# A change to a kernel

A Trainium2 kernel in raw Bass. Each change is traced through the code before it is run; then its result is given, and at the end why.

## The inputs

From the reference program:

~~~python
kernel_name = 'mk_gnn_preln_d1_gnn_r8_b86b4c'
_drawn_inputs = setup_inputs
def setup_inputs(seed: int=0):
    np.random.seed(seed)
    _w = jnp.asarray
    def _rec_inputs():
        import jax
        import jax.numpy as jnp
        _gk = jax.random.key(seed)
        x = -0.000202 + 1 * jax.random.normal(jax.random.fold_in(_gk, 1), (12500, 64), jnp.float32)
        src = jax.random.randint(jax.random.fold_in(_gk, 2), (400000,), 0, 12500, jnp.int32)
        dst = jax.random.randint(jax.random.fold_in(_gk, 3), (400000,), 0, 12500, jnp.int32)
        _o = jnp.argsort(dst, stable=True)
        src = src[_o]
        dst = dst[_o]
        return (x, src, dst)
    x, src, dst = _rec_inputs()
    def _L0_gnn_setup():
        import jax, jax.numpy as jnp
        import numpy as np
        N = 12500
        E = 150000
        D = 64
        L = 3
        key = jax.random.key(seed)
        ks = jax.random.split(key, 8)
        s = 1.0 / np.float32(np.sqrt(D))
        x = jax.random.normal(ks[0], (N, D), jnp.float32)
        edge_index = jax.random.randint(ks[1], (2, E), 0, N, dtype=jnp.int32)
        W1 = jax.random.normal(ks[2], (L, D, D), jnp.float32) * s
        b1 = jnp.zeros((L, D), jnp.float32)
        W2 = jax.random.normal(ks[3], (L, D, D), jnp.float32) * s
        b2 = jnp.zeros((L, D), jnp.float32)
        Wf = jax.random.normal(ks[4], (D, D), jnp.float32) * s
        bf = jnp.zeros((D,), jnp.float32)
        return {'x': x, 'edge_index': edge_index, 'W1': W1, 'b1': b1, 'W2': W2, 'b2': b2, 'Wf': Wf, 'bf': bf}
    _L0_gnn_all = _L0_gnn_setup()
    _L0_gnn_in = {k: v for k, v in _L0_gnn_all.items() if k in ('W1', 'b1', 'W2', 'b2', 'Wf', 'bf')}
    del _L0_gnn_all
    return {'x': x, 'src': src, 'dst': dst, 'L0_gnn_W1': _L0_gnn_in['W1'], 'L0_gnn_b1': _L0_gnn_in['b1'], 'L0_gnn_W2': _L0_gnn_in['W2'], 'L0_gnn_b2': _L0_gnn_in['b2'], 'L0_gnn_Wf': _L0_gnn_in['Wf'], 'L0_gnn_bf': _L0_gnn_in['bf']}
def setup_inputs(seed=0):
    import zlib
    import numpy as np
    out = dict(_drawn_inputs(seed))
    spreads = {'L0_gnn_b1': (0.0, 0.1), 'L0_gnn_b2': (0.0, 0.1), 'L0_gnn_bf': (0.0, 2.0)}
    factors = {'x': 119.276}
    for name, (base, spread) in spreads.items():
        noise = np.random.default_rng([zlib.crc32(name.encode()), seed]).standard_normal(out[name].shape)
        drawn = base * np.exp(spread * noise) if base else spread * noise
        out[name] = jnp.asarray(drawn.astype(out[name].dtype))
    for name, factor in factors.items():
        out[name] = (out[name] * factor).astype(out[name].dtype)
    return out
~~~

## The kernel

This version passes the check below. Parts that the changes do not touch are left out, as marked.

~~~python
from contextlib import ExitStack
import numpy as np
import concourse.bass as bass
from concourse import mybir
from concourse.alu_op_type import AluOpType as ALU
F32, F16, F8 = mybir.dt.float32, mybir.dt.float16, mybir.dt.float8e4
I32, U16, U8 = mybir.dt.int32, mybir.dt.uint16, mybir.dt.uint8
ACT = mybir.ActivationFunctionType
AX = mybir.AxisListType
ds = bass.ds
P = 128
N, D, L, E = 12500, 64, 3, 400000
KT = -(-N // P)
NP = KT * P
TAIL = N - (KT - 1) * P
HALF = NP // 2
HALF_T = KT // 2
REST = (N - (HALF_T - 1) * 2 * P) // 2
HROWS = 2
HI = 32
# ... lines 21 to 29 stand in the diff
FAN = EC // GRAN
LAST_START = (E - WIN) // GRAN
KG = 7
GROUPS = WT // KG
KINDS = 3
RK_UNIT = 16.0
COUNT_UNIT = 2.0 ** -9
WEIGHT_UNIT = 2.0 ** -6
# ... lines 38 to 43 left out
QW = P // QN
# ... lines 45 to 47 left out
COLS = 2 * WORDS + 1
PSLOTS = 2
LAG = 2
WR = 6
NB = 448
SBB = 4
SBC = NB * SBB
SBH = SBC // 2
SBT = SBC // P
SB = NP // SBC
CK = 7
CH = KT // CK
RING = 4
ROUND = 2
# ... lines 62 to 66 left out
MB = 4
BLOCKS = -(-HALF_T // MB)
# ... lines 69 to 73 left out
SCALED = 2.0 ** 10
# ... lines 75 to 81 stand in the diff
        def sb(name, shape, dt):
            return ctx.enter_context(nc.sbuf_tensor(name, shape, dt))
# ... lines 84 to 88 left out
        edges_dram = scratch("edges_dram", (E * 2,), I32)
        h0_dram = scratch("h0_dram", (NP, D), F32)
# ... lines 91 to 94 left out
        hT = sb("hT", [P, HALF], F32)
        msg = sb("msg", [P, KT, D], F32)
# ... lines 97 to 100 left out
        W1b = sb("W1b", [P, L, P], F32)
        W2b = sb("W2b", [P, L, P], F32)
        Wfb = sb("Wfb", [P, P], F32)
        b1s = sb("b1s", [P, L], F32)
# ... lines 105 to 107 left out
        ident = sb("ident", [P, P], F32)
        ident16 = sb("ident16", [P, P], F16)
        ones = sb("ones", [P, P], F32)
        row_iota = sb("row_iota", [P, P], F16)
        word_iota = sb("word_iota", [P, WORDS], F16)
        node_less = sb("node_less", [P, WT], F32)
        row_base = sb("row_base", [P, WT], F32)
# ... lines 115 to 121 left out
        good = sb("good", [P, 4], F32)
        fits = sb("fits", [P, L, 2], F32)
# ... lines 124 to 129 stand in the diff
        arena = sb("arena", [P, ARENA], U8)
        def view(at, shape, dt, rows=P):
            size = {F32: 4, I32: 4, F16: 2, U16: 2, U8: 1}[dt]
            n = size * int(np.prod(shape))
            assert at % 4 == 0 and at + n <= ARENA
            v = arena[0:rows, at:at + n].bitcast(dt)
            if len(shape) == 2:
                v = v.rearrange("p (a b) -> p a b", a=shape[0])
            if len(shape) == 3:
                v = v.rearrange("p (a b c) -> p a b c", a=shape[0], b=shape[1])
# ... lines 140 to 158 stand in the diff
        hot_c, at = view(at, [SLOTS, HW, CPITCH], F16)
        stage, at = view(at, [2, HBYTES // 2], U16)
        ctile, build_end = view(at, [2, HBYTES], U8)
        acc_high, at = view(build_end, [SB, 2, NB], F32)
        ring0, at = view(at, [RING0, CK * SBH], U8)
# ... lines 164 to 171 stand in the diff
        U, at = view(at, [SBH], F32)
        hN, at = view(at, [SBH], F32)
        V, at = view(at, [SBH], F32)
        x_t, at = view(at, [SBT, D], F32)
        out_t, at = view(at, [SBT, D], F32)
        ring_last, at = view(at, [CK * SBH], U8)
# ... lines 178 to 183 left out
        tile_h, at = view(0, [D], F32)
        tile_agg, at = view(at, [D], F32)
        tile_x, at = view(at, [D], F32)
        tile_z, at = view(at, [D], F32)
        tile_hn, at = view(at, [D], F32)
        tile_m, at = view(at, [D], F32)
        zT_g, at = view(at, [P], F32, D)
        uT_g, at = view(at, [P], F32, D)
        hT_g, at = view(at, [P], F32, D)
        vT_g, at = view(at, [P], F32, D)
        e_dst, at = view(at, [1], I32)
        e_src, at = view(at, [1], I32)
        e_to, at = view(at, [1], I32)
        e_srcf, at = view(at, [1], F32)
        e_seen, at = view(at, [1], F32)
        e_msg, at = view(at, [D], F32)
        e_agg, at = view(at, [D], F32)
        e_diag, at = view(at, [P], F32)
        e_same, at = view(at, [P], F32)
        e_before, at = view(at, [P], F32)
# ... lines 204 to 212 stand in the diff
                        "counts_stored_0", "counts_stored_1",
            "hidden0_done", "hidden0_kept", "message0_done", "message_kept",
# ... lines 215 to 222 left out
            "dst_loaded", "src_loaded", "messages", "sums", "vector", "tensor", "added")} for l in range(L)]
# ... lines 224 to 228 left out
        def link(ins, eng):
            chain[0] += 1
            ins.then_inc(s["vector_chain"], 1)
            eng.wait_ge(s["vector_chain"], chain[0])
        passed = {e: sem(f"waits_passed_{e}") for e in ("sync", "scalar", "tensor", "gpsimd")}
        def wait_alone(eng, semaphore, value):
            eng.wait_ge(semaphore, value)
            if not isinstance(value, int):
                eng.sem_inc(passed[{"SP": "sync", "Activation": "scalar", "PE": "tensor", "Pool": "gpsimd"}[eng.engine.name]], 1)
        TILE_SIGNALS = {"tensor": [3] + [6] * (L - 1) + [4], "scalar": [2] + [4] * (L - 1) + [3],
# ... lines 239 to 245 stand in the diff
            return t * each[l + 1] + KT * sum(each[:l + 1])
# ... lines 247 to 258 left out
        stacked_h0 = parts[:].rearrange("p k c -> p (k c)").bitcast(F32).rearrange("p (k w d) -> p k w d", w=2, d=D)
        key_bank = ps[:, 3, :].bitcast(F16)[:, 0:KINDS * P].rearrange("p (j c) -> p j c", j=KINDS)
# ... lines 261 to 266 stand in the diff
            return UNITS * ROUND + g * CH
        TAIL_UNITS = UNITS - FUSED
# ... lines 269 to 275 stand in the diff
        def _(sp):
            def edge_rows(a):
# ... lines 278 to 288 stand in the diff
            for r in (slice(0, D), slice(D, P)):
# ... lines 290 to 292 left out
            sp.wait_ge(s["blocks_cleared"], 3)
            for to, frm in weights:
                if to.ndim == 3 and to.shape[0] == P and frm.ndim == 2:
# ... lines 296 to 308 stand in the diff
                for d in range(2):
# ... lines 310 to 338 left out
            def load_stretch(sbase, l):
                g = sbase + (l - 1) * SB
                for c in range(CH):
                    if c >= RING:
                        wait_alone(sp, s["counts_unpacked"], chunks_before(g) + c - RING + 1)
                    elif not isinstance(g, int):
                        before = max(k for k in range(CH) if k % RING == c % RING)
                        wait_alone(sp, s["counts_unpacked"], chunks_before(g) + before + 1 - CH)
                    elif g:
                        before = max(k for k in range(CH) if k % RING == c % RING)
                        sp.wait_ge(s["counts_unpacked"], chunks_before(g) + before + 1 - CH)
                    elif c < RING0:
                        before = max(n for n in range(ROUND * UNITS) if n % RING0 == c)
# ... lines 352 to 385 stand in the diff
                sp.dma_start(tile_h, (h0_dram if l <= 0 else h_dram)[rows, :]).then_inc(gs["loaded"], 16)
                if l >= 0:
                    sp.dma_start(tile_agg, agg_dram[rows, :]).then_inc(gs["loaded"], 16)
                if l == L - 1:
                    sp.dma_start(tile_x[0:n], x[ds(i * P, n), :]).then_inc(gs["loaded"], 16)
# ... lines 391 to 400 left out
            def edges(l):
# ... lines 402 to 405 left out
                with sp.Fori(0, EDGE_CHUNKS) as c:
                    sp.dma_start(e_dst, dst[ds(c * P, P)].unsqueeze(1)).then_inc(es[l]["dst_loaded"], 16)
                    sp.dma_start(e_src, src[ds(c * P, P)].unsqueeze(1)).then_inc(es[l]["src_loaded"], 16)
                    wait_alone(sp, es[l]["added"], c * 16 + 16)
            general(sp, tile, edges)
        @block.gpsimd
# ... lines 412 to 430 stand in the diff
            nc.gpsimd.tensor_scalar(row_iota[:], row_iota[:], 1.0 / RK_UNIT, 0.0, ALU.mult, ALU.add).then_inc(
# ... lines 432 to 449 stand in the diff
                if t % KG == 0 or t < WR:
                    pool.wait_ge(s["starts_found"], t // KG + 1)
                if t >= WR:
                    pool.wait_ge(s["keys_turned"], t - WR + 1)
# ... lines 454 to 481 left out
            def edges(l):
# ... lines 483 to 485 left out
                with pool.Fori(0, EDGE_CHUNKS) as c:
# ... lines 487 to 493 left out
                    pool.indirect_dma_start(agg_dram, bass.IndirectOffsetOnAxis(ap=e_to, axis=0), e_agg, None,
                                            bounds_check=NP - 1, oob_is_err=False).then_inc(es[l]["added"], 16)
            general(pool, None, edges)
        @block.vector
# ... lines 498 to 545 stand in the diff
            link(v.tensor_tensor(tmp, tmp, var, ALU.mult), dve)
# ... lines 547 to 555 stand in the diff
                return v.tensor_tensor(out, numbers.rearrange("p (m two) -> p m two", two=2).unsqueeze(1).to_broadcast(shape),
# ... lines 557 to 616 left out
            def lower_parts(l, n):
                t = slice(n * CK, (n + 1) * CK)
                dve.wait_ge(s["scale_made"], l + 1)
                dve.wait_ge(s["upper_made"], l * CH + n + 1)
                v.scalar_tensor_tensor(parts[:, t, D:P], msg[:, t, :], scal[:, l, 5:6], parts[:, t, 0:D], ALU.mult,
                                       ALU.subtract).then_inc(s["parts_made"], 1)
# ... lines 623 to 663 left out
            def finish(l, i, w):
# ... lines 665 to 668 left out
                if l < L - 1:
                    to = halves[:, ds(i * 7 + first, n), :, :]
                    v.tensor_tensor(to, bank, b2row[:, l + 1:l + 2, :].unsqueeze(1).to_broadcast([P, n, 2, D]),
                                    ALU.add).then_inc(s["m_kept"], 1)
                    dve.wait_ge(s["m_kept"], g * 2 + w + 1)
                    v.tensor_reduce(peak[:, ds(i * 2 + w, 1)], to, AX.XYZ, ALU.max,
                                    apply_absolute_value=True).then_inc(s["peak_found"], 1)
# ... lines 676 to 686 stand in the diff
                first = before[0] < l
# ... lines 688 to 714 left out
            for k in range(BUILD * HG):
# ... lines 716 to 724 left out
                if h == 2 and u >= 0:
# ... lines 726 to 739 stand in the diff
            unpack_tail(ROUND * FUSED + 1)
# ... lines 741 to 776 left out
                dve.wait_ge(gs["loaded"], tiles_before("loaded", l, i) + TILE_SIGNALS["loaded"][l + 1])
# ... lines 778 to 792 left out
            def edges(l):
                with dve.Fori(0, EDGE_CHUNKS) as c:
# ... lines 795 to 810 left out
                    v.tensor_tensor(e_agg, e_agg, ps[:, 7, 0:D], ALU.add).then_inc(es[l]["vector"], 1)
            general(dve, tile, edges)
# ... lines 813 to 824 stand in the diff
                    act.wait_ge(s["fans_counted"], n - 1)
                for k in range(KG):
                    a.activation(sign_out[:, n % 2, k, :], fan(n)[:, k, 0:FAN], ACT.Sign, scale=-1.0,
# ... lines 828 to 835 stand in the diff
            a.activation(stat[:, 2, :], stat[:, 1, :], ACT.Sqrt).then_inc(s["root_made"], 1)
            def relate_rows(t):
# ... lines 838 to 844 stand in the diff
# ... lines 845 to 848 left out
# ... lines 849 to 858 stand in the diff
# ... lines 859 to 861 left out
                to = stage[:, h % 2, :].rearrange("p (m g two) -> p g m two", g=HI, two=2)[:, q % 2 * QW:(q % 2 + 1) * QW, :, :]
# ... lines 863 to 870 left out
            def upper_parts(l, n):
                t = slice(n * CK, (n + 1) * CK)
                if l == 1:
                    if n < CH - ROUND:
                        act.wait_ge(s["sums_done"], SBB * (FUSED + 1))
                    else:
                        act.wait_ge(s["sums_done"], SBB * UNITS)
                    act.wait_ge(s["m_kept"], 2 * (n // ROUND + 1))
                if l == 2:
                    last = SB - 1
                    if n < CH - 1:
                        act.wait_ge(s["counts_used"], used_before(last) + n + 1)
                    else:
                        act.wait_ge(s["sums_done"], (UNITS + SB) * SBB)
                    if n >= EARLY[l]:
                        act.wait_ge(s["m_kept"], 2 * l * SB)
                a.activation(parts[:, t, 0:D], msg[:, t, :], ACT.Copy, scale=scal[:, l, 5:6]).then_inc(s["upper_made"], 1)
            for k in range(BUILD * HG):
# ... lines 889 to 894 left out
# ... lines 895 to 914 stand in the diff
# ... lines 915 to 953 left out
            def tile(l, i):
# ... lines 955 to 963 left out
                if l < L - 1:
                    act.wait_ge(gs["tensor"], pe_before + (2 if l == -1 else 5))
                    a.activation(vT_g, ps[0:D, 4, 0:P], relu, bias=b1s[0:D, l + 1:l + 2]).then_inc(gs["scalar"], 1)
            general(act, tile, None)
# ... lines 968 to 973 stand in the diff
                if n >= 2:
                    pe.wait_ge(s["fans_counted"], n - 1)
# ... lines 976 to 981 left out
            def turn_keys(n):
                pe.wait_ge(windows_gathered[n % WR], 16 * (n // WR + 1))
                pe.wait_ge(s["rows_relative"], n + 1)
# ... lines 985 to 1005 stand in the diff
                for q in (2 * k, 2 * k + 1):
                    if q >= PSLOTS:
                        pe.wait_ge(s["batch_kept"], q - PSLOTS + 1)
                    for c in range(QW):
                        w = q % 2 * QW + c
                        last = t.matmul(product(q)[:, c, 0:COLS], hot_r[:, slot, w, :], hot_c8[:, slot, w, 0:COLS], start=True,
                                        stop=True)
# ... lines 1013 to 1019 stand in the diff
                if m:
                    pe.wait_ge(s["message_kept"], m)
                for c in range(min(MB, HALF_T - m * MB)):
                    last = t.matmul(ps[:, 2, c * P:(c + 1) * P], uS[:, c * P:(c + 1) * P], W2b[:, 0, :], start=True, stop=True)
                last.then_inc(s["message0_done"], 1)
# ... lines 1025 to 1033 left out
            def add_bank(u, b):
# ... lines 1035 to 1042 left out
                for c in range(ROUND):
                    pe.wait_ge(s["low_unpacked" if b < 2 else "counts_unpacked"], ROUND * u + c + 1)
                    last = multiply_chunk(u, c, b, b % 2, c == ROUND - 1)
                last.then_inc(s["sums_done"], 1)
            for k in range(BUILD * HG):
# ... lines 1048 to 1056 stand in the diff
                    add_bank(unit_of(j), h)
# ... lines 1058 to 1188 left out
~~~

## The check

Each version is built for the chip and then run in the instruction-level simulator with its race detector on. The run must end, and the outputs must be finite and agree with the reference within bounds. A version can fail by a data race, a semaphore race, a deadlock, NaN or inf, wrong values, a read of memory that it has not written, or a refusal by the build. The simulator fills memory that was never written with NaN and refuses most reads of bytes that still belong to an earlier tile.

## Change 1, to the kernel above

~~~diff
--- before.py
+++ after.py
@@ -21,9 +21,11 @@
 LP = 25
 HBYTES = LP * HI * 4
 ROWB = HROWS * HBYTES
-HSRC = 2 * HBYTES
 WIN = 128
 WT = NP // 2 // P
+EVENS = -(-WT // 2)
+def pair_at(place):
+    return 2 * place if place < EVENS else 2 * (place - EVENS) + 1
 GRAN = 16
 EP = 125
 EC = E // EP
@@ -75,7 +77,8 @@
 SCALED_LIMIT = 2.0 ** 15
 EPS = 1e-5
 LN_SUM_TO_MEAN = 1.0 / D
-CONSTANTS = 11
+CONSTANTS = 13
+X_PIECES = [(0, 3), (3, 4), (4, 7)]
 def gnn_kernel(nc, x, src, dst, W1, b1, W2, b2, Wf, bf, out):
     ctx = ExitStack()
     with ctx:
@@ -124,6 +127,7 @@
         good_i = sb("good_i", [1, 1], I32)
         row_edges = sb("row_edges", [P, BUILD * QN, QW], F16)
         key_now = sb("key_now", [P, 2, KINDS, P // 2, 2], F16)
+        keys_row = sb("keys_row", [P, 2, WIN], F16)
         rk_now = sb("rk_now", [P, WIN], F16)
         uS = sb("uS", [P, MB * P], F32)
         ARENA = 108032
@@ -140,19 +144,23 @@
             return v, at + n
         dst_t, at = view(0, [EC], I32, EP)
         src_t, at = view(at, [EC], I32, EP)
-        pk, at = view(at, [EC, 2], I32, EP)
+        pk, at = view(at, [FAN, 2 * GRAN], I32, EP)
         e1, at = view(at, [EC], I32, EP)
         e2, at = view(at, [EC], I32, EP)
-        e3, at = view(at, [EC], F32, EP)
+        shift, at = view(at, [EP], F32, EP)
+        firsts, at = view(at, [FAN], F32, EP)
         e4, at = view(at, [EC], I32, EP)
-        e5 = hT[0:EP, 0:EC]
-        pk_row = pk.bitcast(F32).rearrange("p (c f) -> p c f", f=2) if len(pk.shape) == 2 else pk.bitcast(F32)
-        pk_half = pk.rearrange("p c f -> p (c f)").bitcast(F16).rearrange("p (c f) -> p c f", f=4)
-        dst_before = msg[:].rearrange("p k d -> p (k d)").bitcast(I32)[0:EP, 0:EC]
+        e5 = hT[0:EP, 0:EC].bitcast(I32)
+        def by_units(a):
+            return a.rearrange("p (c g) -> p c g", g=GRAN)
+        pk_words = pk.rearrange("p c f -> p (c f)")
+        pk_row = pk_words.bitcast(F32).rearrange("p (c f) -> p c f", f=2 * GRAN)[:, :, 0:GRAN]
+        pk_half = pk_words.bitcast(F16).rearrange("p (c f) -> p c f", f=4 * GRAN)
+        pk_column, pk_weight = pk_half[:, :, 2 * GRAN:3 * GRAN], pk_half[:, :, 3 * GRAN:4 * GRAN]
         step = parts[:].rearrange("p k c -> p (k c)").bitcast(F32)
         scrap = row_edges[:].rearrange("p a b -> p (a b)")
         nodes = scrap.bitcast(F32)[0:EP, 0:KG * P]
-        tops = scrap.bitcast(F32)[0:EP, KG * P:KG * P + 1]
+        tops = firsts[:, 0:1]
         rises = scrap.bitcast(F32)[0:EP, KG * P + 2:KG * P + 2 + FAN + 1]
         sign_out = scrap[:, 2 * (KG * P + 4 + FAN + 1):][:, 0:2 * KG * FAN].rearrange("p (a k f) -> p a k f", a=2, k=KG)
         hot_r, at = view(0, [SLOTS, HW, P], F16)
@@ -164,8 +172,10 @@
         spread, at = view(at, [WIDE, 2, CK * SBH], U8)
         win, at = view(at, [WR, 2 * WIN], I32)
         assert at <= ARENA
-        win_row = win.rearrange("p t c -> p (t c)").bitcast(F32).rearrange("p (t c f) -> p t c f", c=WIN, f=2)
-        win_half = win.rearrange("p t c -> p (t c)").bitcast(F16).rearrange("p (t c f) -> p t c f", c=WIN, f=4)
+        win_words = win.rearrange("p t c -> p (t c)")
+        win_row = win_words.bitcast(F32).rearrange("p (t c f) -> p t c f", t=WR, f=2 * GRAN)[:, :, :, 0:GRAN]
+        win_half = win_words.bitcast(F16).rearrange("p (t c f) -> p t c f", t=WR, f=4 * GRAN)
+        win_keys = win_half[:, :, :, 2 * GRAN:4 * GRAN].rearrange("p t c (j g) -> p t j c g", j=2)
         hot_c8 = hot_c.rearrange("p h c w -> p (h c w)").bitcast(F8).rearrange(
             "p (h c b) -> p h c b", h=SLOTS, c=HW)
         zP, at = view(0, [SBC], F32)
@@ -204,9 +214,9 @@
         below, at = view(at, [P], F32)
         ps = ctx.enter_context(nc.psum_tensor("ps", [P, 8, 512], F32))
         s = {n: sem(n) for n in (
-            "dst_loaded", "src_loaded", "before_cleared", "before_loaded", "x_loaded", "weights_loaded", "blocks_cleared",
-            "constants_made", "x_padded", "tops_made", "rises_made", "steps_made", "fans_made", "fans_counted", "starts_found",
-            "low_bits_cut", "bits_scaled", "edges_packed", "edges_stored",
+            "dst_loaded", "src_loaded", "x_even_loaded", "x_odd_loaded", "weights_loaded", "blocks_cleared",
+            "constants_made", "x_padded", "shift_made", "firsts_made", "firsts_shifted", "rises_made", "steps_made", "fans_made", "fans_counted", "starts_found",
+            "columns_cut", "edges_packed", "edges_stored",
             "vector_chain", "variance_made", "root_made", "h0_made", "h0_stored", "h0_turned", "h0_kept",
             "x_centred", "squares_made", "rows_relative", "keys_turned", "keys_kept", "cols_made", "hots_made",
             "batch_multiplied", "batch_kept", "counts_turned",
@@ -239,7 +249,7 @@
                         "vector": [2] + [3] * (L - 1) + [3], "loaded": [16] + [32] * (L - 1) + [48],
                         "stored": [16] + [32] * (L - 1) + [16]}
         EDGE_CHUNKS = E // P
-        TURNS = -(-HALF_T // 4)
+        BOTH = (slice(0, 2 * EVENS), slice(2 * EVENS, KT))
         WEIGHT_LOADS = 16
         def tiles_before(kind, l, t):
             each = TILE_SIGNALS[kind]
@@ -261,6 +271,10 @@
         def product(quarter):
             bank = 4 + 2 * (quarter % PSLOTS)
             return ps[:, bank:bank + 2, :].rearrange("p two n -> p (two n)").rearrange("p (c n) -> p c n", n=PITCH)
+        SCALE_AT = 2 * BLOCKS + 2
+        def parts_at(k):
+            n = k - SCALE_AT if k <= SCALE_AT + 2 else (k - SCALE_AT + 2) // 2 if (k - SCALE_AT) % 2 == 0 else CH
+            return n - 1 if 1 <= n <= CH else None
         def unit_of(j):
             return j - AHEAD if j >= AHEAD else -1
         def chunks_before(g):
@@ -269,7 +283,7 @@
         def used_before(g):
             return TAIL_UNITS + g * (CH - 1)
         def fan(n):
-            return ps[:, n % 2 * 4:n % 2 * 4 + 4, :].rearrange("p b n -> p (b n)").rearrange(
+            return ps[:, (n + 1) % 2 * 4:(n + 1) % 2 * 4 + 4, :].rearrange("p b n -> p (b n)").rearrange(
                 "p (c n) -> p c n", n=256)[:, 0:KG, :]
         block = ctx.enter_context(nc.Block())
         @block.sync
@@ -278,11 +292,18 @@
                 return a.rearrange("(p c) -> p c", p=EP)
             for r in (slice(0, 112), slice(112, EP)):
                 sp.dma_start(dst_t[r], edge_rows(dst)[r]).then_inc(s["dst_loaded"], 16)
-            sp.wait_ge(s["before_cleared"], 1)
-            for a, b in ((0, 112), (112, EP - 1)):
-                sp.dma_start(dst_before[a + 1:b + 1], edge_rows(dst)[a:b]).then_inc(s["before_loaded"], 16)
             for r in (slice(0, 112), slice(112, EP)):
                 sp.dma_start(src_t[r], edge_rows(src)[r]).then_inc(s["src_loaded"], 16)
+            whole = (WT - 1) * 2 * P
+            def pairs(a, odd):
+                return a[0:whole, :].rearrange("(k two p w) d -> two p k (w d)", two=2, p=P, w=2)[odd]
+            def last_pair(a):
+                return a[whole:N, :].rearrange("(p w) d -> p (w d)", w=2)
+            msg_rows = msg[:].rearrange("p (k w) d -> p k (w d)", w=2)
+            sp.wait_ge(s["x_padded"], 1)
+            sp.dma_start(msg_rows[:, 0:EVENS - 1, :], pairs(x, 0)).then_inc(s["x_even_loaded"], 16)
+            sp.dma_start(msg_rows[0:REST, EVENS - 1, :], last_pair(x)).then_inc(s["x_even_loaded"], 16)
+            sp.dma_start(msg_rows[:, EVENS:WT, :], pairs(x, 1)).then_inc(s["x_odd_loaded"], 16)
             weights = [(W1s[0:D], W1.rearrange("l k m -> k l m")), (W1s[D:P], W1.rearrange("l k m -> k l m")),
                        (W2s[:], W2.rearrange("l k m -> k l m")), (Wfs[:], Wf),
                        (b2row[:], b2.rearrange("l d -> (l d)").partition_broadcast(P)), (bfrow[:], bf.partition_broadcast(P))]
@@ -296,13 +317,15 @@
                     to = to.rearrange("p l d -> p (l d)")
                 with nc.allow_non_contiguous_dma(reason="192 biases"):
                     sp.dma_start(to, frm).then_inc(s["weights_loaded"], 16)
-            sp.wait_ge(s["edges_packed"], 1)
+            sp.wait_ge(s["edges_packed"], 2)
             for r in (slice(0, 112), slice(112, EP)):
-                sp.dma_start(edges_dram.rearrange("(p c) -> p c", p=EP)[r], pk.rearrange("p c f -> p (c f)")[r]).then_inc(
-                    s["edges_stored"], 16)
+                sp.dma_start(edges_dram.rearrange("(p c) -> p c", p=EP)[r], pk_words[r]).then_inc(s["edges_stored"], 16)
             sp.wait_ge(s["h0_made"], 2)
-            sp.dma_start(h0_dram.rearrange("(k p w) d -> p k (w d)", p=P, w=2),
-                         stacked_h0.rearrange("p k w d -> p k (w d)")).then_inc(s["h0_stored"], 16)
+            h0_rows = stacked_h0.rearrange("p k w d -> p k (w d)")
+            sp.dma_start(pairs(h0_dram, 0), h0_rows[:, 0:EVENS - 1, :]).then_inc(s["h0_stored"], 16)
+            sp.dma_start(h0_dram[whole:NP, :].rearrange("(p w) d -> p (w d)", w=2), h0_rows[:, EVENS - 1, :]).then_inc(
+                s["h0_stored"], 16)
+            sp.dma_start(pairs(h0_dram, 1), h0_rows[:, EVENS:WT, :]).then_inc(s["h0_stored"], 16)
             def store_counts(k):
                 sp.wait_ge(s["counts_turned"], k + 1)
                 j, h = k // HG, k % HG
@@ -352,34 +375,37 @@
                         sp.wait_ge(s["counts_unpacked"], before + 1)
                     sp.dma_start(ring(c % RING).rearrange("p (k n) -> p k n", k=CK),
                                  counts_rows[c][:, :, ds(sbase * SBH, SBH)]).then_inc(counts_loaded[c % RING], 16)
-            def load_x(sbase):
-                sp.dma_start(x_t.rearrange("p (k w) d -> p k (w d)", w=2),
-                             x[ds((sbase - 1) * SBC, SBC), :].rearrange("(k p w) d -> p k (w d)", p=P, w=2)).then_inc(
-                    s["x_again"], 16)
-            for l in range(1, L):
-                load_stretch(0, l)
-                with sp.Fori(1, SB) as i:
-                    if l == L - 1:
-                        load_x(i)
-                    load_stretch(i, l)
-                    if l == L - 1:
-                        wait_alone(sp, s["out_made"], 2 * i)
-                        sp.dma_start(out[ds((i - 1) * SBC, SBC), :].rearrange("(k p w) d -> p k (w d)", p=P, w=2),
-                                     out_t.rearrange("p (k w) d -> p k (w d)", w=2)).then_inc(s["out_stored"], 16)
-            sp.wait_ge(s["out_made"], 2 * (SB - 1))
-            last = (SB - 1) * SBC
-            pieces = [(slice(0, 6), last, P), (slice(6, 7), (WT - 1) * 2 * P, REST)]
-            for k, at, n in pieces:
-                rows = (k.stop - k.start) * 2 * n
-                sp.dma_start(x_t.rearrange("p (k w) d -> p k (w d)", w=2)[0:n, k, :],
-                             x[at:at + rows, :].rearrange("(k p w) d -> p k (w d)", p=n, w=2)).then_inc(s["x_again"], 16)
-            sp.wait_ge(s["out_made"], 2 * SB)
-            for k, at, n in pieces:
-                rows = (k.stop - k.start) * 2 * n
-                sp.dma_start(out[at:at + rows, :].rearrange("(k p w) d -> p k (w d)", p=n, w=2),
-                             out_t.rearrange("p (k w) d -> p k (w d)", w=2)[0:n, k, :]).then_inc(s["out_stored"], 16)
-            sp.wait_ge(s["out_stored"], 16 * (SB - 1 + 2))
-            sp.wait_ge(s["h0_stored"], 16)
+            def stretch_rows(a, st, piece, mine):
+                lo, hi = X_PIECES[piece]
+                place = st * KG + lo
+                mine = mine.rearrange("p (k w) d -> p k (w d)", w=2)
+                if place <= EVENS - 1 < place + hi - lo:
+                    assert hi - lo == 1
+                    return last_pair(a), mine[0:REST, lo, :]
+                odd = int(place >= EVENS)
+                k = place - odd * EVENS
+                return pairs(a, odd)[:, k:k + hi - lo, :], mine[:, lo:hi, :]
+            def load_x(st):
+                for piece in range(len(X_PIECES)):
+                    frm, to = stretch_rows(x, st, piece, x_t)
+                    sp.dma_start(to, frm).then_inc(s["x_again"], 16)
+            def store_out(st):
+                sp.wait_ge(s["out_made"], 2 * (st + 1))
+                for piece in range(len(X_PIECES)):
+                    to, frm = stretch_rows(out, st, piece, out_t)
+                    sp.dma_start(to, frm).then_inc(s["out_stored"], 16)
+            load_stretch(0, 1)
+            with sp.Fori(1, SB) as i:
+                load_stretch(i, 1)
+            load_stretch(0, 2)
+            load_x(0)
+            for st in range(1, SB):
+                load_stretch(st, 2)
+                store_out(st - 1)
+                load_x(st)
+            store_out(SB - 1)
+            sp.wait_ge(s["out_stored"], 48 * SB)
+            sp.wait_ge(s["h0_stored"], 48)
             def tile(l, i):
                 rows = ds(i * P, P)
                 n = TAIL if isinstance(i, int) else P
@@ -412,19 +438,22 @@
         def _(pool):
             for blocks in (W1b, W2b, Wfb):
                 nc.gpsimd.memset(blocks[:], 0.0).then_inc(s["blocks_cleared"], 1)
-            nc.gpsimd.memset(dst_before[0:1], 0).then_inc(s["before_cleared"], 1)
+            nc.gpsimd.memset(msg[:, 2 * EVENS - 2:2 * EVENS, :], 0.0).then_inc(s["x_padded"], 1)
             nc.gpsimd.memset(ones[:], 1.0).then_inc(s["constants_made"], 1)
-            nc.gpsimd.iota(nodes, pattern=[[2 * P, KG], [2, P]], base=0, channel_multiplier=0,
+            pool.wait_ge(s["constants_made"], 1)
+            nc.gpsimd.affine_select(out=shift, in_=ones[0:EP, 0:EP], compare_op=ALU.is_equal, fill=0.0, base=1,
+                                    pattern=[[-1, EP]], channel_multiplier=1).then_inc(s["shift_made"], 1)
+            nc.gpsimd.iota(nodes, pattern=[[4 * P, KG], [2, P]], base=0, channel_multiplier=0,
                            allow_small_or_imprecise_dtypes=True).then_inc(s["constants_made"], 1)
-            nc.gpsimd.iota(node_less[:], pattern=[[2 * P, WT]], base=0, channel_multiplier=2,
-                           allow_small_or_imprecise_dtypes=True).then_inc(s["constants_made"], 1)
-            nc.gpsimd.iota(row_base[:], pattern=[[2 * P, WT]], base=0, channel_multiplier=2,
-                           allow_small_or_imprecise_dtypes=True).then_inc(s["constants_made"], 1)
+            for a in (node_less, row_base):
+                for to, count, base in ((a[:, 0:EVENS], EVENS, 0), (a[:, EVENS:WT], WT - EVENS, 2 * P)):
+                    nc.gpsimd.iota(to, pattern=[[4 * P, count]], base=base, channel_multiplier=2,
+                                   allow_small_or_imprecise_dtypes=True).then_inc(s["constants_made"], 1)
             nc.gpsimd.iota(row_iota[:], pattern=[[1, P]], base=0, channel_multiplier=0,
                            allow_small_or_imprecise_dtypes=True).then_inc(s["constants_made"], 1)
             nc.gpsimd.iota(word_iota[:], pattern=[[1, WORDS]], base=0, channel_multiplier=0,
                            allow_small_or_imprecise_dtypes=True).then_inc(s["constants_made"], 1)
-            pool.wait_ge(s["constants_made"], 6)
+            pool.wait_ge(s["constants_made"], 8)
             nc.gpsimd.tensor_scalar(node_less[:], node_less[:], 1.0, -0.5, ALU.mult, ALU.add).then_inc(s["constants_made"], 1)
             nc.gpsimd.tensor_scalar(row_base[:], row_base[:], -HI * HROWS / RK_UNIT, 0.0, ALU.mult, ALU.add).then_inc(
                 s["constants_made"], 1)
@@ -432,18 +461,10 @@
                 s["constants_made"], 1)
             nc.gpsimd.affine_select(out=ident[:], in_=ones[:], compare_op=ALU.is_equal, fill=0.0, base=0,
                                     pattern=[[-1, P]], channel_multiplier=1).then_inc(s["constants_made"], 1)
-            pool.wait_ge(s["constants_made"], 10)
+            pool.wait_ge(s["constants_made"], 12)
             nc.gpsimd.tensor_copy(ident16[:], ident[:]).then_inc(s["constants_made"], 1)
-            pool.wait_ge(s["constants_made"], CONSTANTS)
-            pool.wait_ge(s["rises_made"], 1)
-            nc.gpsimd.memset(msg[:, KT - 2:KT, :], 0.0).then_inc(s["x_padded"], 1)
-            pool.wait_ge(s["x_padded"], 1)
-            msg_rows = msg[:].rearrange("p (k w) d -> p k (w d)", w=2)
-            whole = (HALF_T - 1) * 2 * P
-            pool.dma_start(msg_rows[:, 0:HALF_T - 1, :], x[0:whole, :].rearrange("(k p w) d -> p k (w d)", p=P, w=2)).then_inc(
-                s["x_loaded"], 16)
-            pool.dma_start(msg_rows[0:REST, HALF_T - 1, :], x[whole:N, :].rearrange("(p w) d -> p (w d)", w=2)).then_inc(
-                s["x_loaded"], 16)
+            pool.wait_ge(s["columns_cut"], 1)
+            nc.gpsimd.tensor_copy(pk_column, by_units(e5)).then_inc(s["edges_packed"], 1)
             pool.wait_ge(s["edges_stored"], 32)
             nc.gpsimd.memset(hot_c[:, :, :, WORDS:WORDS + 1].bitcast(U16), 0x38).then_inc(s["constants_made"], 1)
             def gather(t):
@@ -498,48 +519,58 @@
         def _(dve):
             v = nc.vector
             dve.wait_ge(s["dst_loaded"], 32)
-            v.tensor_copy(tops, dst_t[:, 0:1]).then_inc(s["tops_made"], 1)
-            dve.wait_ge(s["before_loaded"], 32)
+            v.tensor_copy(firsts, by_units(dst_t)[:, :, 0]).then_inc(s["firsts_made"], 1)
             dve.wait_ge(s["constants_made"], CONSTANTS)
             link(v.memset(rises[:, FAN:FAN + 1], float(FAN)), dve)
-            v.tensor_tensor(rises[:, 0:FAN], dst_t.rearrange("p (c g) -> p c g", g=GRAN)[:, :, 0],
-                            dst_before.rearrange("p (c g) -> p c g", g=GRAN)[:, :, 0], ALU.subtract).then_inc(
-                s["rises_made"], 1)
-            dve.wait_ge(s["tops_made"], 1)
-            for n in range(GROUPS):
-                v.tensor_scalar(step[0:EP, n * KG * P:(n + 1) * KG * P], nodes, float(2 * P * KG * n), tops, ALU.add,
-                                ALU.is_gt).then_inc(s["steps_made"], 1)
+            dve.wait_ge(s["firsts_made"], 1)
+            def node_steps(n):
+                places = range(n * KG, (n + 1) * KG)
+                for run in ([p for p in places if p < EVENS], [p for p in places if p >= EVENS]):
+                    if run:
+                        a, b = run[0], run[-1] + 1
+                        last = v.tensor_scalar(step[0:EP, a * P:b * P], nodes[:, 0:(b - a) * P], float(2 * P * pair_at(a)), tops,
+                                               ALU.add, ALU.is_gt)
+                last.then_inc(s["steps_made"], 1)
+            node_steps(0)
+            dve.wait_ge(s["firsts_shifted"], 1)
+            v.tensor_tensor(rises[:, 0:FAN], firsts, ps[0:EP, 0, 0:FAN], ALU.subtract).then_inc(s["rises_made"], 1)
+            for n in range(1, GROUPS):
+                node_steps(n)
             dve.wait_ge(s["src_loaded"], 32)
-            v.tensor_scalar(e1, src_t, 3, None, ALU.bitwise_and).then_inc(s["low_bits_cut"], 1)
-            v.tensor_scalar(e2, src_t, 4, None, ALU.bitwise_and).then_inc(s["low_bits_cut"], 1)
-            v.tensor_scalar(e3, src_t, float(HSRC), None, ALU.is_ge)
-            link(v.tensor_scalar(e4, src_t, 8, None, ALU.logical_shift_right), dve)
-            link(v.scalar_tensor_tensor(pk_half[:, :, 2], e3, -float(LP), e4, ALU.mult, ALU.add), dve)
-            link(v.tensor_scalar(e4, src_t, 3, HI - 1, ALU.logical_shift_right, ALU.bitwise_and), dve)
-            link(v.scalar_tensor_tensor(e5, e3, float(HI), e4, ALU.mult, ALU.add), dve)
-            link(v.scalar_tensor_tensor(pk_row[:, :, 0], dst_t, float(HI * HROWS), e5, ALU.mult, ALU.add), dve)
-            dve.wait_ge(s["bits_scaled"], 2)
-            v.tensor_tensor(pk_half[:, :, 3], e1.bitcast(F32), e2.bitcast(F32), ALU.mult).then_inc(s["edges_packed"], 1)
-            for n in range(GROUPS):
+            v.tensor_scalar(e5, src_t, 9, None, ALU.logical_shift_right).then_inc(s["columns_cut"], 1)
+            link(v.tensor_scalar(e4, src_t, 3, HI * HROWS - 1, ALU.logical_shift_right, ALU.bitwise_and), dve)
+            v.scalar_tensor_tensor(pk_row, by_units(dst_t), float(HI * HROWS), by_units(e4), ALU.mult, ALU.add)
+            v.tensor_scalar(e1, src_t, 3, None, ALU.bitwise_and)
+            link(v.tensor_scalar(e2, src_t, 4, None, ALU.bitwise_and), dve)
+            link(v.tensor_scalar(e2.bitcast(F32), e2, 32.0 * 255 / 4, 32.0, ALU.mult, ALU.add), dve)
+            v.scalar_tensor_tensor(pk_weight, by_units(e1), 0.25, by_units(e2.bitcast(F32)), ALU.add, ALU.mult).then_inc(
+                s["edges_packed"], 1)
+            def find_starts(n):
                 t = slice(n * KG, (n + 1) * KG)
                 dve.wait_ge(s["fans_counted"], n + 1)
                 link(v.scalar_tensor_tensor(start_f[:, t], signs[:, t], 0.5, rows_before[:, t], ALU.mult, ALU.add), dve)
                 link(v.tensor_scalar(start_f[:, t], start_f[:, t], FAN / 2 - FAN - 1.0, 0.0, ALU.add, ALU.max), dve)
                 v.tensor_scalar(start_i[:, t], start_f[:, t], float(LAST_START), None, ALU.min).then_inc(s["starts_found"], 1)
-            dve.wait_ge(s["x_loaded"], 32)
+            for n in range(3):
+                find_starts(n)
             sq = parts[:].rearrange("p k c -> p (k c)").bitcast(F32).rearrange("p (k d) -> p k d", d=D)
             mean, var, inv, tmp = (stat[:, j, :] for j in range(4))
-            link(v.tensor_reduce(mean, msg[:], AX.X, ALU.add), dve)
-            link(v.tensor_scalar(mean, mean, LN_SUM_TO_MEAN, None, ALU.mult), dve)
-            both = (slice(0, HALF_T), slice(HALF_T, KT))
-            for t in both:
-                v.tensor_tensor(msg[:, t, :], msg[:, t, :], mean[:, t].unsqueeze(2).to_broadcast([P, HALF_T, D]),
+            for w, (t, loaded, count) in enumerate(zip(BOTH, ("x_even_loaded", "x_odd_loaded"), (32, 16))):
+                n = t.stop - t.start
+                dve.wait_ge(s[loaded], count)
+                link(v.tensor_reduce(mean[:, t], msg[:, t, :], AX.X, ALU.add), dve)
+                link(v.tensor_scalar(mean[:, t], mean[:, t], LN_SUM_TO_MEAN, None, ALU.mult), dve)
+                v.tensor_tensor(msg[:, t, :], msg[:, t, :], mean[:, t].unsqueeze(2).to_broadcast([P, n, D]),
                                 ALU.subtract).then_inc(s["x_centred"], 1)
-            for w, t in enumerate(both):
+            for n in range(3, 5):
+                find_starts(n)
+            for w, t in enumerate(BOTH):
                 dve.wait_ge(s["squares_made"], w + 1)
                 last = v.tensor_reduce(var[:, t], sq[:, t, :], AX.X, ALU.add)
             link(last, dve)
             v.tensor_scalar(var, var, LN_SUM_TO_MEAN, EPS, ALU.mult, ALU.add).then_inc(s["variance_made"], 1)
+            for n in range(5, GROUPS):
+                find_starts(n)
             dve.wait_ge(s["root_made"], 1)
             link(v.reciprocal(inv, inv), dve)
             link(v.tensor_tensor(tmp, inv, inv, ALU.mult), dve)
@@ -547,9 +578,9 @@
             link(v.tensor_scalar(tmp, tmp, -0.5, 1.5, ALU.mult, ALU.add), dve)
             link(v.tensor_tensor(inv, inv, tmp, ALU.mult), dve)
             h0 = parts[:].rearrange("p k c -> p (k c)").bitcast(F32).rearrange("p (k d) -> p k d", d=D)
-            for t in both:
+            for t in BOTH:
                 v.scalar_tensor_tensor(h0[:, t, :], msg[:, t, :], 0.0,
-                                       inv[:, t].unsqueeze(2).to_broadcast([P, HALF_T, D]), ALU.max,
+                                       inv[:, t].unsqueeze(2).to_broadcast([P, t.stop - t.start, D]), ALU.max,
                                        ALU.mult).then_inc(s["h0_made"], 1)
             def compare_keys(out, numbers, width, key):
                 shape = [P, HW, width // 2, 2]
@@ -676,11 +707,11 @@
                 else:
                     to, old = (a.rearrange("p (k w) d -> p k w d", w=2)[:, first:first + n, :, :] for a in (out_t, x_t))
                     if w == 0 and not (isinstance(i, int) and i == 0):
-                        dve.wait_ge(s["out_stored"], 16 * i)
+                        dve.wait_ge(s["out_stored"], 48 * i)
                     v.tensor_tensor(to, bank, bfrow[:].unsqueeze(1).unsqueeze(1).to_broadcast([P, n, 2, D]),
                                     ALU.add).then_inc(s["m_kept"], 1)
                     dve.wait_ge(s["m_kept"], g * 2 + w + 1)
-                    dve.wait_ge(s["x_again"], 16 * i + (32 if isinstance(i, int) and i == SB - 1 else 16))
+                    dve.wait_ge(s["x_again"], 48 * i + 48)
                     v.tensor_tensor(to, to, old, ALU.add).then_inc(s["out_made"], 1)
             def stretch(l, i, before, last=False):
                 read_sums(*before)
@@ -726,14 +757,14 @@
                     unpack_high(ROUND * u + 1)
                 if h == 3 and 0 <= unit_of(j + 1) < FUSED:
                     unpack_low(ROUND * unit_of(j + 1))
-                if k >= 2 and k % 2 == 0 and k // 2 - 1 < BLOCKS:
+                if k >= 3 and k % 2 == 1 and k // 2 - 1 < BLOCKS:
                     keep_message(k // 2 - 1)
-                if k == 2 * BLOCKS:
+                if k == SCALE_AT - 1:
                     find_peak(0, BLOCKS, BLOCKS)
-                if k == 2 * BLOCKS + 1:
+                if k == SCALE_AT:
                     make_scale(0)
-                if k >= 2 * BLOCKS + 2 and k % 2 == 0 and (k - 2 * BLOCKS - 2) // 2 < CH:
-                    lower_parts(0, (k - 2 * BLOCKS - 2) // 2)
+                if parts_at(k) is not None:
+                    lower_parts(0, parts_at(k))
             for k in range(BUILD * HG - LAG, BUILD * HG):
                 turn_counts(k)
             unpack_tail(ROUND * FUSED)
@@ -813,12 +844,8 @@
         @block.scalar
         def _(act):
             a = nc.scalar
-            act.wait_ge(s["low_bits_cut"], 1)
-            a.activation(e1.bitcast(F32), e1, ACT.Copy, scale=32.0, bias=8.0).then_inc(s["bits_scaled"], 1)
-            act.wait_ge(s["low_bits_cut"], 2)
-            a.activation(e2.bitcast(F32), e2, ACT.Copy, scale=255.0 / 4, bias=1.0).then_inc(s["bits_scaled"], 1)
             act.wait_ge(s["constants_made"], CONSTANTS)
-            for n in range(GROUPS):
+            def count_fans(n):
                 t = slice(n * KG, (n + 1) * KG)
                 act.wait_ge(s["fans_made"], n + 1)
                 if n >= 2:
@@ -828,8 +855,9 @@
                                  bias=node_less[:, n * KG + k:n * KG + k + 1], accum_out=signs[:, n * KG + k:n * KG + k + 1])
                 a.copy(rows_before[:, t], fan(n)[:, :, FAN]).then_inc(s["fans_counted"], 1)
             squares = parts[:].rearrange("p k c -> p (k c)").bitcast(F32).rearrange("p (k d) -> p k d", d=D)
-            for w in range(2):
-                t = slice(w * HALF_T, (w + 1) * HALF_T)
+            for n in range(GROUPS):
+                count_fans(n)
+            for w, t in enumerate(BOTH):
                 act.wait_ge(s["x_centred"], w + 1)
                 a.activation(squares[:, t, :], msg[:, t, :], ACT.Square).then_inc(s["squares_made"], 1)
             act.wait_ge(s["variance_made"], 1)
@@ -838,7 +866,8 @@
                 act.wait_ge(windows_gathered[t % WR], 16 * (t // WR + 1))
                 if t:
                     act.wait_ge(s["keys_turned"], t)
-                a.activation(rk_now[:], win_row[:, t % WR, :, 0], ACT.Identity, scale=1.0 / RK_UNIT,
+                a.copy(keys_row[:].rearrange("p j (c g) -> p j c g", g=GRAN), win_keys[:, t % WR, :, :, :])
+                a.activation(by_units(rk_now[:]), win_row[:, t % WR, :, :], ACT.Identity, scale=1.0 / RK_UNIT,
                              bias=row_base[:, t:t + 1]).then_inc(s["rows_relative"], 1)
             def keep_keys(t, u):
                 if t:
@@ -849,10 +878,10 @@
             relate_rows(0)
             keep_keys(0, 0)
             keep_keys(0, 1)
-            for n in range(TURNS):
-                w = min(4, HALF_T - 4 * n) * P
-                act.wait_ge(s["h0_turned"], n + 1)
-                a.copy(hT[:, n * 4 * P:n * 4 * P + w], ps[:, 4 + n % 2, 0:w]).then_inc(s["h0_kept"], 1)
+            def keep_h0(m):
+                n = min(MB, HALF_T - m * MB) * P
+                act.wait_ge(s["h0_turned"], m + 1)
+                a.copy(hT[:, m * MB * P:m * MB * P + n], ps[:, 1, 0:n]).then_inc(s["h0_kept"], 1)
             act.wait_ge(s["weights_loaded"], 16 * WEIGHT_LOADS)
             def keep_batch(q):
                 h = q // 2
@@ -895,20 +924,23 @@
                 keep_batch(2 * k)
                 keep_batch(2 * k + 1)
                 if k % 2 == 0 and k // 2 < BLOCKS:
+                    keep_h0(k // 2)
+                if k == 1:
+                    act.wait_ge(s["weights_loaded"], 16 * WEIGHT_LOADS)
+                if k % 2 == 1 and k // 2 < BLOCKS:
                     m, n = k // 2, min(MB, HALF_T - k // 2 * MB) * P
                     act.wait_ge(s["hidden0_done"], m + 1)
                     if m:
                         act.wait_ge(s["message0_done"], m)
-                    a.activation(uS[:, 0:n], ps[:, m % 2, 0:n], ACT.Relu, bias=b1s[:, 0:1]).then_inc(s["hidden0_kept"], 1)
+                    a.activation(uS[:, 0:n], ps[:, 0, 0:n], ACT.Relu, bias=b1s[:, 0:1]).then_inc(s["hidden0_kept"], 1)
                 if h in (1, 3) and j < BUILD - 1:
                     keep_keys(j + 1, h // 2)
-                if k >= 2 * BLOCKS + 2 and k % 2 == 0 and (k - 2 * BLOCKS - 2) // 2 < CH:
-                    n = (k - 2 * BLOCKS - 2) // 2
-                    if n == 0:
+                if parts_at(k) is not None:
+                    if parts_at(k) == 0:
                         act.wait_ge(s["message_kept"], BLOCKS)
                         act.wait_ge(s["scale_made"], 1)
-                        act.wait_ge(s["h0_stored"], 16)
-                    upper_parts(0, n)
+                        act.wait_ge(s["h0_stored"], 48)
+                    upper_parts(0, parts_at(k))
             keep_sums(FUSED - 1, SBB - 1, (SBB - 1) % 2)
             for b in range(SBB):
                 keep_sums(FUSED, b, b)
@@ -968,6 +1000,9 @@
         @block.tensor
         def _(pe):
             t = nc.tensor
+            pe.wait_ge(s["shift_made"], 1)
+            pe.wait_ge(s["firsts_made"], 1)
+            t.matmul(ps[0:EP, 0, 0:FAN], shift, firsts, start=True, stop=True).then_inc(s["firsts_shifted"], 1)
             pe.wait_ge(s["rises_made"], 1)
             for n in range(GROUPS):
                 pe.wait_ge(s["steps_made"], n + 1)
@@ -985,21 +1020,20 @@
                 if n:
                     pe.wait_ge(s["keys_kept"], 2 * n)
                 t.transpose(key_bank[:, 0, :], rk_now[:], ident16[:])
-                for j in (2, 3):
-                    last = t.transpose(key_bank[:, j - 1, :], win_half[:, n % WR, :, j], ident16[:])
+                for j in range(2):
+                    last = t.transpose(key_bank[:, 1 + j, :], keys_row[:, j, :], ident16[:])
                 last.then_inc(s["keys_turned"], 1)
             turn_keys(0)
-            pe.wait_ge(s["h0_made"], 2)
-            for n in range(TURNS):
-                if n >= 2:
-                    pe.wait_ge(s["h0_kept"], n - 1)
-                for j in range(min(4, HALF_T - 4 * n)):
-                    last = t.transpose(ps[:, 4 + n % 2, j * P:(j + 1) * P],
-                                       stacked_h0[:, 4 * n + j, :, :].rearrange("p w d -> p (w d)"), ident[:])
+            pe.wait_ge(s["constants_made"], CONSTANTS + 1)
+            def turn_h0(m):
+                if m == 0:
+                    pe.wait_ge(s["h0_made"], 2)
+                else:
+                    pe.wait_ge(s["h0_kept"], m)
+                for c in range(min(MB, HALF_T - m * MB)):
+                    last = t.transpose(ps[:, 1, c * P:(c + 1) * P],
+                                       stacked_h0[:, MB * m + c, :, :].rearrange("p w d -> p (w d)"), ident[:])
                 last.then_inc(s["h0_turned"], 1)
-            pe.wait_ge(s["weights_loaded"], 16 * WEIGHT_LOADS)
-            pe.wait_ge(s["constants_made"], CONSTANTS + 1)
-            pe.wait_ge(s["h0_kept"], TURNS)
             def multiply_group(k):
                 slot = k % SLOTS
                 pe.wait_ge(s["hots_made"], k + 1)
@@ -1013,7 +1047,12 @@
                     last.then_inc(s["batch_multiplied"], 1)
             def make_hidden(m):
                 n = min(MB, HALF_T - m * MB) * P
-                t.matmul(ps[:, m % 2, 0:n], W1b[:, 0, :], hT[:, m * MB * P:m * MB * P + n], start=True, stop=True).then_inc(
+                if m == 0:
+                    pe.wait_ge(s["weights_loaded"], 16 * WEIGHT_LOADS)
+                else:
+                    pe.wait_ge(s["hidden0_kept"], m)
+                pe.wait_ge(s["h0_kept"], m + 1)
+                t.matmul(ps[:, 0, 0:n], W1b[:, 0, :], hT[:, m * MB * P:m * MB * P + n], start=True, stop=True).then_inc(
                     s["hidden0_done"], 1)
             def make_message(m):
                 pe.wait_ge(s["hidden0_kept"], m + 1)
@@ -1048,9 +1087,11 @@
                 j, h = k // HG, k % HG
                 multiply_group(k)
                 if k % 2 == 0 and k // 2 < BLOCKS:
+                    turn_h0(k // 2)
+                if k % 2 == 1 and k // 2 < BLOCKS:
                     make_hidden(k // 2)
-                if k % 2 == 1 and k // 2 < BLOCKS:
-                    make_message(k // 2)
+                if k % 2 == 0 and 1 <= k // 2 <= BLOCKS:
+                    make_message(k // 2 - 1)
                 if h == 1 and j < BUILD - 1:
                     turn_keys(j + 1)
                 if unit_of(j) >= 0:
~~~

### Trace

1. Hunks in order.
- Constants: HSRC goes; EVENS = 25 (WT = 6272 // 128 = 49), `pair_at`, CONSTANTS 11 to 13, X_PIECES.
- New `keys_row`; `pk` becomes [200, 32] (EC = 3200, FAN = 200); `e3` gives way to `shift`, `firsts`; `dst_before` goes; `tops` moves into `firsts`; `win` views follow the new layout.
- Semaphores renamed; BOTH = tiles 0:50 and 50:98; SCALE_AT = 28 (BLOCKS = 13), `parts_at`; `fan(n)` swaps bank groups.
- Sync: x loads into `msg` move here from Pool, even pairs first; three DMAs each for h0, x again and out.
- Pool: pad memset moved up before `ones`, `shift`, split iotas, copy into `pk_column`.
- Vector: `firsts`, `node_steps`, `rises` from bank 0, new packing, `find_starts` interleaved with the layer norm, counts of 48, schedule shifted by one k.
- Scalar: the two `bits_scaled` activations go; copy into `keys_row`; `keep_h0` from bank 1; Relu from bank 0.
- Tensor: shift matmul into bank 0; transposes from `keys_row`; `turn_h0` into bank 1; new waits in `make_hidden`.

2. `constants_made`: `ones` 1, `nodes` 2, four iotas 3 to 6, `row_iota` 7, `word_iota` 8, which matches `wait_ge(..., 8)`. Three scalings and `ident` give 12, `ident16` 13, the `hot_c` memset 14 = CONSTANTS + 1. The wait for 1 is issued while only the `ones` memset can increment. All counts agree.

3. `shift`, `firsts`, bank 0. `shift[p, j]` is 1 where 1 + p − j = 0, so output row j is `firsts[j−1]`, and row 0 is 0, as the old cleared `dst_before[0:1]` was. The matmul waits on `shift_made` and `firsts_made`; Vector reads `ps[0:EP, 0, 0:FAN]` after `firsts_shifted`, one PSUM input only. `fan(0)` is banks 4 to 7, `fan(1)` banks 0 to 3; both are written after `pe.wait_ge(s["rises_made"], 1)`, which closes the overwrite of bank 0.

4. Packing on Vector. `pk_row` reads `e4` after its `link`. `e1` is written with no increment, then `e2` with a `link`; the Trainium skill page "PSUM — Partial Sum Buffer" gives the VectorE queue as strict FIFO, and two linked instructions lie between the `e1` write and its read. Weight: (s&3 + 0.25)·(32 + 2040·(s&4)) is 8 or 8192·0.25 = 2048 at s&3 = 0; the old form gave (32·(s&3) + 8)·(1 or 256), the same. The largest value, 3.25·8192 = 26624, fits fp16. `edges_packed` gets one increment from Vector and one from Pool, and Sync waits for the full 2. `e5` sits in `hT`; `keep_h0` overwrites it only after gathered windows, which follow `edges_stored`.

5. Source order. Column = src >> 9 (0 to 24), row bit 5 = bit 8 of src, the parity of the 256-node pair. Evens first: place p < 25 is pair 2p, the rest 2(p−25)+1. Pair 48 is place 24 = stretch 3, piece (3, 4), one wide, so the assert holds; stretch 3 piece (4, 7) starts at place 25, odd, k = 0. `pairs` covers 12288 rows, 24 per parity; `last_pair` has 212 rows, REST = 106. `x_even_loaded` waits for 32 and `x_odd_loaded` for 16, full counts. The pad memset covers tiles 48:50 and precedes the loads through `x_padded`.

6. `x_again`, `out_stored`. `load_x(st)` follows `store_out(st − 1)`, which waits on `out_made` ≥ 2·st, so `x_t` is free and the waits for 48·i + 48 meet whole batches. The store of stretch i needs `out_made` 2(i+1), which follows Vector's wait for 48·i. In stretch 3, partitions 106 to 127 of slot 3 keep data of stretch 2 and are not stored.

7. `step` aliases `parts`, as do `squares`. Does the Square overwrite steps still being read? Scalar runs all `count_fans` first, the last waiting on `fans_made` ≥ 7, which closes it. No cycle: `find_starts(3..4)` need only `fans_counted`, and Scalar gives all seven before waiting on `x_centred`.

8. `keys_row`. Write against earlier transposes: `act.wait_ge(s["keys_turned"], t)`. Read: `pe.wait_ge(s["rows_relative"], n + 1)`, an increment on the activation issued after the copy. The same skill page lists the ScalarE queue as strict FIFO; the passing code leans on this pattern in `count_fans`, where only the last copy increments, and the ordering here is by that queue rule. Ring reuse of `win` waits on `keys_turned` ≥ t − WR + 1, which follows `rows_relative`.

9. Banks 0 and 1 in the loop. `turn_h0(m)` waits `h0_kept` ≥ m; `keep_h0(m)` waits `h0_turned` ≥ m+1; `make_hidden(m)` waits `hidden0_kept` ≥ m and `h0_kept` ≥ m+1. At k = 0 the first write of bank 1 follows `fan(5)` reads through windows, `starts_found`, and `h0_made`, which Vector issues after `find_starts(6)` waited on `fans_counted` ≥ 7. Order: turn at k = 2m, hidden and Relu at 2m+1, message at 2m+2, `keep_message(m)` at 2m+3; the last is k = 27, then `find_peak` at 27, `make_scale` at 28.

10. A second user of banks 0 and 1? `add_bank` calls `multiply_chunk(u, c, b, b % 2, ...)` and `keep_sums(..., (SBB - 1) % 2)` mirrors it. The old code held banks 0 and 1 until `make_hidden(12)` at k = 24; the new holds bank 1 until k = 24 and bank 0 until the Relu at k = 25. AHEAD and `multiply_chunk` are left out, so the first k of `add_bank` cannot be fixed; h runs to 3, so units begin at a multiple of 4, and 24 and 25 share j = 6.

11. `parts_at`: k = 28 gives n = 0, None; 29 gives part 0; 30 part 1; 31 gives n = CH = 14 through the `else CH` branch, which passes `1 <= n <= CH` and returns 13. So k = 31, 33, 35 and every later odd k return part 13, while k = 32 gives n = 3, part 2, and k = 54 part 13. The old code made each part once, in order.

12. Effect. At k = 31 both engines make part 13, so `upper_made` and `parts_made` each gain one extra. Scalar: part 0 gives 1, part 1 gives 2, part 13 gives 3, part 2 gives 4. Vector at k = 31 runs `lower_parts(0, 13)` with `dve.wait_ge(s["upper_made"], 14)`. Scalar increments once per k from 29, so 14 arrives at k = 42. Scalar at k = 32 and later needs `keep_batch`, hence `batch_multiplied`, hence `pe.wait_ge(s["hots_made"], k + 1)`. The hots come from `compare_keys` on Vector in its own k loop; `hot_r` has SLOTS slots and LAG = 2, and keys for group j+1 are kept by Scalar only during j. Vector held at k = 31 cannot lead by eleven steps: its later hots come after that wait in its own loop; also, j = 10 keys are needed and `key_now` holds two halves of one group.

13. Weighing. Steps 2 to 9 close; step 10 stays open on unseen lines. Step 12 gives a cycle on every schedule: Vector waits for `upper_made` 14, Scalar waits on Tensor, Tensor waits on `hots_made` from Vector. Scalar's early write of part 13 touches `parts` columns no waiting engine reads yet, after `h0_stored` 48. The forecast is a deadlock at k = 31.

Verdict before the run: it deadlocks (chance of passing: 4 in 100).

### Result

The version deadlocked.

~~~text
DeadlockException: Deadlock detected!
simulate(): machine quiescent with 6 timeline(s) still parked — deadlock:
  Core 0: DVE waits for ACT, ACT waits for DVE.
  The program has branches, so an instruction said to be still to come may never run.
  Core 0: DVE is stuck at I-2705 (TensorScalarPtr, kernel.py:652): upper_made (Sem146) is 3 and must be >= 14. ACT I-6612 (Activation, kernel.py:916) would add 1, but comes 5 instructions after I-6606, where ACT is stuck; 121 more instructions would add to it.
  Core 0: ACT is stuck at I-6606 (EventSemaphore, just before kernel.py:892): counts_turned (Sem135) is 30 and must be >= 31. DVE I-2714 (StreamTranspose, kernel.py:593) would add 1, but comes 6 instructions after I-2705, where DVE is stuck; 165 more instructions would add to it.
  Core 0: SP is stuck at I-239 (DMACopy, kernel.py:335): counts_turned (Sem135) is 30 and must be >= 31. DVE I-2714 (StreamTranspose, kernel.py:593) would add 1, but comes 6 instructions after I-2705, where DVE is stuck; 165 more instructions would add to it.
  Core 0: PL is stuck at I-1973 (RegisterMove, just before kernel.py:475): keys_turned (Sem129) is 9 and must be >= 10. PE I-10489 (Matmult, kernel.py:1024) would add 1, but comes 84 instructions after I-10397, where PE is stuck; 39 more instructions would add to it.
  Core 0: PE is stuck at I-10397 (EventSemaphore, just before kernel.py:1045): hots_made (Sem132) is 32 and must be >= 33. DVE I-2711 (TensorTensor, kernel.py:606) would add 1, but comes 4 instructions after I-2705, where DVE is stuck; 163 more instructions would add to it.
~~~

## Trying a fix

Steps 11 and 12 found it. `upper_made` is 3 and the stuck Vector wait wants 14, because `else CH` gives part 13 at k = 31. This repair makes odd k after 30 return None; changing `parts_at` corrects both callers.

~~~diff
--- before.py
+++ after.py
@@ -274,5 +274,5 @@
         SCALE_AT = 2 * BLOCKS + 2
         def parts_at(k):
-            n = k - SCALE_AT if k <= SCALE_AT + 2 else (k - SCALE_AT + 2) // 2 if (k - SCALE_AT) % 2 == 0 else CH
+            n = k - SCALE_AT if k <= SCALE_AT + 2 else (k - SCALE_AT + 2) // 2 if (k - SCALE_AT) % 2 == 0 else 0
             return n - 1 if 1 <= n <= CH else None
         def unit_of(j):
~~~

With 0 for odd k, n fails `1 <= n` and no part is made. Parts 0 and 1 fall at k = 29 and 30, then one at each even k from 32, so part 13 falls at 54 and `upper_made` reaches 14 in order. Space and other counts stay. The risk is a later fault that the deadlock hid: the sums sharing banks 0 and 1, or the new x and out pieces. Passing is likelier than not. Chance of passing: 82 in 100.

The patched version passed the check.

The run confirms that the repaired map ends the deadlock and that no second fault shows in the simulator; the patched version was not run on a chip. It cures the fault, adds no wait and gives up no part of the change. In the two k loops `lower_parts` and `upper_parts` both take their index from `parts_at`, so no other place needs mending. The forecast's "With 0 for odd k" holds only after k = 30: k = 29 gives part 0.

## Why change 1 failed

The deciding rule comes from the code: `dve.wait_ge(s["upper_made"], l * CH + n + 1)` computes a count from a part's index, so it holds only if each part is made once and in order. In the passing kernel the conditions `k % 2 == 0` and `< CH` gave exactly that order. `CH` cannot stand for "no part", because `1 <= n <= CH` accepts it; 0 can. A chip would hang too (not run): the Trainium skill page "Debugging Trainium Hangs" names unsatisfiable semaphore waits as a cause.

The trace in hindsight. Steps 11 and 12 decided it, and their values for the stuck wait hold.

Step 13, "Scalar waits on Tensor", is false: Scalar is stuck on `counts_turned`, which Vector increments, so the cycle has two engines; the Scalar wait itself is in left-out lines. Step 12, "`upper_made` and `parts_made` each gain one extra", is false for `parts_made`: Vector stops before that increment, after two parts.

Step 12's "j = 10" and "`key_now` holds two" rested on the unprinted `HG` and `keep_keys`. Step 10 rested on left-out lines, and its "held banks 0 and 1 until `make_hidden(12)` at k = 24" is false for bank 1: the old `ps[:, m % 2, 0:n]` last used bank 1 at m = 11, k = 22. The patched version keeps the lines of steps 8 and 10 and passes, which settles both for the simulator only.

To carry over. When a change replaces a loop condition by a function that maps the step to a part index or None, tabulate it for odd, even and boundary steps, and test its "nothing here" value against its own range check. Then compare each wait computed from that index with the increments issued by that step.
